# A change to a kernel

A Trainium2 kernel in raw Bass. Each change is traced through the code before it is run; then its result is given, and at the end why.

## The inputs

From the reference program:

~~~python
kernel_name = 'mk_adaln_d1_jaxref_r8_c929d4'
~~~

The reference program's inputs, by name, type and shape:

~~~text
L0_attn_x: float32 [16, 256, 128]
L0_attn_ln1_w: float32 [128]
L0_attn_Wq: float32 [128, 128]
L0_attn_Wk: float32 [128, 128]
L0_attn_Wv: float32 [128, 128]
L0_attn_rel_bias: float32 [32, 16]
L0_attn_scale: float32 [16]
L0_attn_Wo: float32 [128, 128]
L0_attn_ln2_w: float32 [128]
L0_attn_W1: float32 [128, 512]
L0_attn_W2: float32 [512, 128]
L0_ffn_gate_w: float32 [32, 128]
L0_ffn_w1: float32 [32, 128, 96]
L0_ffn_w3: float32 [32, 128, 96]
L0_ffn_w2: float32 [32, 96, 128]
L0_ffn_e_bias: float32 [32]
L0_c: float32 [16, 128]
L0_wmod: float32 [128, 768]
~~~

## The kernel

This version passes the check below. Parts that the changes do not touch are left out, as marked.

~~~python
from contextlib import ExitStack
import numpy as np
import concourse.bass as bass
from concourse import mybir
ALU = mybir.AluOpType
ACT = mybir.ActivationFunctionType
F32 = mybir.dt.float32
BF16 = mybir.dt.bfloat16
I32 = mybir.dt.int32
U32 = mybir.dt.uint32
AX_X = mybir.AxisListType.X
RMAX = bass.bass_isa.ReduceOp.max
P = 128
NB, SEQ, D = 16, 256, 128
TPB = SEQ // P
NT = NB * TPB
H, HD = 16, 8
HID = 512
NBUCKET, MAXDIST = 32, 128
NE, TOPK, INNER = 32, 4, 96
# ... lines 21 to 28 left out
DW = 144
YROWS = NT * P * TOPK
REGION = NB * SEQ + P
DUMMY = NE * REGION
XTILES = NT * TOPK + NE
XG = 4
XSTEPS = XTILES // XG
GROUP = 4
NPAIR = NB // 2
S_A, S_B = 0, 2
# ... lines 39 to 50 left out
def build(nc, x, ln1_w, Wq, Wk, Wv, rel_bias, scale, Wo, ln2_w, W1, W2, gate_w, w1, w3, w2, e_bias, c, wmod,
          onehot, out):
    ctx = ExitStack()
    with ctx:
        def sb(name, shape, dt=F32):
            return ctx.enter_context(nc.sbuf_tensor(name, shape, dt))
        def sem(name):
            return ctx.enter_context(nc.semaphore(name))
        def dram(name, shape):
            return nc.dram_tensor(name, shape, F32, kind="Internal").ap()
        mod_rows = dram("mod_rows", (NB, 6 * D))
# ... lines 62 to 65 left out
        ident = sb("ident", [P, P])
# ... lines 67 to 70 left out
        ones = sb("ones", [P, 1])
# ... lines 72 to 92 left out
        moda = mod_flat[:, 0:NB * 2 * D].rearrange("p (b m d) -> p b m d", b=NB, m=2)
        wm = mod_flat[:, NB * 2 * D:NB * 2 * D + 6 * D]
        X = sb("X", [P, NT, D])
        Y = sb("Y", [P, NT, D])
# ... lines 97 to 100 left out
        stats = sb("stats", [P, NT, 6])
        mean = sb("mean", [P, NT])
        var = sb("var", [P, NT])
        rstd = sb("rstd", [P, NT])
        st1 = sb("st1", [P, NT])
        st2 = sb("st2", [P, NT])
# ... lines 107 to 117 left out
        QKT = sb("QKT", [P, GROUP * TPB * TOPK * DW])
        QM = [QKT[:, i * (QH + 1) * SEQ:i * (QH + 1) * SEQ + QH * SEQ].rearrange("p (j t) -> p j t", j=QH)
              for i in range(2)]
        KT = [QKT[:, i * (QH + 1) * SEQ + QH * SEQ:(i + 1) * (QH + 1) * SEQ] for i in range(2)]
        V = [sb(f"V{i}", [P, TPB, H, 32]) for i in range(2)]
# ... lines 123 to 140 left out
        mrow = hid_flat[1][0:NB, 0:6 * D].rearrange("b (m d) -> b m d", m=6)
        mtmp = hid_flat[1][0:NB, 6 * D:8 * D].rearrange("b (m d) -> b m d", m=2)
        oneh = hid_flat[0][0:NBUCKET, 0:RL]
        drow = hid_flat[0][0:H, RL:2 * RL]
        h2_flat = [QKT[:, i * TPB * TOPK * DW:(i + 1) * TPB * TOPK * DW] for i in range(GROUP)]
# ... lines 146 to 164 left out
        place_no = sb("place_no", [P, NT * TOPK])
# ... lines 166 to 175 left out
        pad_row = sb("pad_row", [P, DW])
# ... lines 177 to 182 left out
        xgT = [V[1][:, i, :, :].rearrange("p h s -> p (h s)") for i in range(2)]
# ... lines 184 to 191 left out
        acc = [V[0][:, :, :, :].rearrange("p t h s -> p (t h s)")[:, i * SEQ:(i + 1) * SEQ].rearrange(
            "p (t d) -> p t d", t=TPB) for i in range(4)]
        def summed_on_pe(b):
# ... lines 195 to 201 stand in the diff
            qn_done qkt_done
            qkt_act qkt_dve qk_done l_ready g_max g_in g_dve exp_done pv_done yt_ready o2_done o3_done o4_done
            ynt_ready o5_done y_ready
# ... lines 205 to 212 left out
        def at(b, *batches):
            return isinstance(b, int) and b in batches
        def bank(b, n=512, m=0):
            return PS[:, b, m:m + n]
# ... lines 217 to 229 left out
        def settle(eng):
            eng.sem_inc(s["settled"], 1)
        class Steps:
            def __init__(self, eng, name, start=0, alone=False):
                self.eng, self.sem, self.n, self.at, self.alone = eng, s[name], start, 0, alone
# ... lines 235 to 238 left out
            def wait(self):
                self.eng.wait_ge(self.sem, self.at + self.n)
                if self.alone:
                    settle(self.eng)
# ... lines 243 to 259 left out
        def mean_var(dve, step, n=NT, mean=mean, var=var, tmp=rstd, st1=st1, st2=st2):
# ... lines 261 to 269 left out
        def load_many(engine, table, at, top, n=8):
            return nc.values_load_multi_w_load_instructions(
                table[:, bass.ds(at, n)], engines=[engine], min_val=0, max_val=top,
                skip_runtime_bounds_check_because="every entry is clamped where the table is made")[1]
        def row_stats(dve, step, src):
            for n in range(NT):
# ... lines 276 to 282 left out
        def _(sp):
            sp.dma_start(csb[:, :], c).then_inc(s["ld_c"], 16)
            sp.dma_start(wm, wmod).then_inc(s["ld_wm"], 16)
            sp.dma_start(relb[:, :], rel_bias).then_inc(s["ld_b"], 16)
            sp.dma_start(oneh[:, :], onehot).then_inc(s["ld_b"], 16)
            sp.dma_start(scol[:, :], scale.rearrange("(h a) -> h a", a=1)).then_inc(s["ld_b"], 16)
            sp.dma_start(srep[:, :], scale.rearrange("(h a b) -> h a b", a=1, b=1).to_broadcast([H, HD, 1])
                         ).then_inc(s["ld_b"], 16)
# ... lines 291 to 304 stand in the diff
                             bass.AP(dist_row.tensor, j * RL, [[0, P], [QH * RL, QH], [1, RL]])
                             ).then_inc(s[f"rep_dist{j}"], 16)
            def skew(j):
                sp.wait_ge(s[f"rep_dist{j}"], 16)
                heads = BIAS[:, 2 * j:2 * j + 2, :].rearrange("p u (i w) -> p (u i) w", w=HW)
                for first, w in ((0, SEQ), (SEQ, P)):
                    src = bass.AP(dist_rep.tensor, j * P * RL + P, [[RL - 1, P], [QH * P * RL, QH], [1, w]])
# ... lines 312 to 321 stand in the diff
            skew(3)
            for dst, src in (*((wo[g * QH * HD:(g + 1) * QH * HD, :], Wo.rearrange("(c g d) n -> g c d n", c=QH, g=QH)[g])
# ... lines 324 to 326 left out
                             (ebias[:, :], e_bias.rearrange("(a e) -> a e", a=1).to_broadcast([P, NE])),
                             (w2e[:, :, :], w2.rearrange("e i d -> i e d"))):
                sp.dma_start(dst, src).then_inc(s["ld_v"], 16)
            sp.wait_ge(s["zero_ready"], 1)
            sp.dma_start(bass.AP(xs.tensor, 0, [[DW, P], [REGION * DW, NE + 1], [1, DW]]),
                         pad_row[:, :].unsqueeze(1).to_broadcast([P, NE + 1, DW])).then_inc(s["zero_done"], 16)
            sp.wait_ge(s["h_ready"], NB)
            sp.dma_start(modb[:, :, :, :].rearrange("p b m d -> p b (m d)"),
                         bass.AP(mod_rows.tensor, 2 * D, [[0, P], [6 * D, NB], [1, 4 * D]])).then_inc(s["ld_mod"], 16)
            sp.wait_ge(s["l_ready"], NB * UNITS + 2)
            w13v = w13.rearrange("p (e g i) -> p e g i", e=NE, g=2)
            sp.dma_start(w13v[:, :, 0, :], w1.rearrange("e d i -> d e i")).then_inc(s["ld_e"], 16)
            sp.dma_start(w13v[:, :, 1, :], w3.rearrange("e d i -> d e i")).then_inc(s["ld_e"], 16)
            sp.wait_ge(s["t_ready"], 1)
# ... lines 341 to 343 left out
            def load_pair(rows, buf):
                for j in range(2 * XG):
                    sp.dma_start(xg[buf + j // XG][:, j % XG, :],
                                 xs[bass.ds(rows[j], P), :]).then_inc(s[f"x_rows{buf + j // XG}"], 16)
            first, second = rows_at(0), rows_at(2)
            sp.wait_ge(s["scat0"], 16 * NT * TOPK // 2)
            sp.wait_ge(s["scat1"], 16 * NT * TOPK // 2)
            load_pair(first, 0)
            load_pair(second, 2)
            with sp.Fori(0, XSTEPS // 4 - 1) as four:
                i = four * 4
                for pair in range(2):
                    rows = rows_at(i + 2 * pair + 4)
                    sp.wait_ge(s["xt_ev"], i + 2 * pair + 2 + 2)
                    load_pair(rows, 2 * pair)
            for par in range(2):
                sp.wait_ge(s[f"yst{par}"], 16 * XG * XSTEPS // 2)
            ysv = ys[0:YROWS, :].rearrange("(b p t k) d -> b p (t k d)", b=NB, t=TPB, p=P)
            for b in range(NB):
                r = b % len(G)
                if b >= len(G):
                    sp.wait_ge(s[f"g_free{r}"], 1)
                sp.dma_start(G[r].rearrange("p t k d -> p (t k d)"), ysv[b]).then_inc(s[f"g_rows{r}"], 16)
# ... lines 367 to 372 stand in the diff
            st(pool.memset(rest[:, :], 1.0))
            st.wait()
            for m in (ident, identb):
# ... lines 376 to 378 left out
            pool.affine_select(out=tri[:, :], in_=tri[:, :], compare_op=ALU.is_ge, fill=0.0, base=-1,
                               pattern=[[1, P]], channel_multiplier=-1)
# ... lines 381 to 387 stand in the diff
            pool.iota(place_no[:, :], [[P * TPB * TOPK, NB], [1, TPB * TOPK]], base=0, channel_multiplier=TPB * TOPK,
# ... lines 389 to 400 stand in the diff
            nqk = 2 * TPB * H
            STEPS_N = 15
            def scale_h(b, par):
                pool.wait_ge(s["xh_ready"], b + 1)
                settle(pool)
                pool.tensor_tensor(HB[par][:, :, :], XH[:, :, :], moda[:, bass.ds(b, 1), 1, :].to_broadcast([P, TPB, D]),
                                   ALU.mult).then_inc(s["h_scaled"], 1)
            def shift_h(b, par):
                pool.wait_ge(s["h_scaled"], b + 1)
                settle(pool)
                pool.tensor_tensor(HB[par][:, :, :], HB[par][:, :, :],
                                   moda[:, bass.ds(b, 1), 0, :].to_broadcast([P, TPB, D]), ALU.add).then_inc(s["h_ready"], 1)
            def keep_h(b, par):
                pool.wait_ge(s["h_ready"], b + 1)
                settle(pool)
                pool.tensor_copy(tok(Y, b, 0, TPB), HB[par][:, :, :]).then_inc(s["h_kept"], 1)
            def h_rows(b, par):
                if b >= 2:
                    pool.wait_ge(s["hT_ready"], b - 1)
                    settle(pool)
# ... lines 421 to 423 left out
            def squares(b, par):
                pool.wait_ge(s["raw_done"], b + 1)
                settle(pool)
                qk = RAW[par][:, :, 0:2 * D].rearrange("p t (q d) -> p t q d", q=2)
                pool.tensor_tensor(sq[:, :].rearrange("p (q t d) -> p t q d", q=2, t=TPB), qk, qk,
                                   ALU.mult).then_inc(s["sq_done"], 1)
            def norms(b, hb=None, par=None):
                step = Steps(pool, "pool_n", alone=True)
                step.at = (b - 1) * STEPS_N
                pool.wait_ge(s["ss_ready"], b + 1)
                settle(pool)
                step(pool.tensor_scalar(em[:, :], arg[:, nqk:], KQ_EPS, None, ALU.mult))
                step.wait()
                step(pool.tensor_tensor(arg[:, 0:nqk].rearrange("p (q t h) -> p q t h", q=2, t=TPB),
                                        nt1[:, 0:nqk].rearrange("p (q t h) -> p q t h", q=2, t=TPB),
                                        em[:, :].unsqueeze(1).unsqueeze(3).to_broadcast([P, 2, TPB, H]), ALU.add))
# ... lines 440 to 460 left out
            def values(b, par):
                pool.wait_ge(s["rs_done"], b + 1)
                if not at(b, 0):
                    pool.wait_ge(s["pv_done"], (b - 1) * 4 + 2)
                settle(pool)
                for t in range(TPB):
                    last = pool.tensor_scalar(V[par][:, t, :, 0:HD].rearrange("p (g c) d -> p c g d", c=QH),
                                              RAW[par][:, t, 2 * D:3 * D].rearrange("p (c g d) -> p c g d", c=QH, g=QH),
                                              rs[:, nqk + t:nqk + t + 1], None, ALU.mult)
                last.then_inc(s["v_ready"], 1)
            def row_max(b, units):
                with pool.If(big == 1):
                    for u in units:
                        pool.wait_ge(s["g_in"], b * UNITS + u + 1)
                        settle(pool)
                        pool.partition_all_reduce(LM[:, :], L[u % 2][:, :], P, RMAX).then_inc(s["g_max"], 1)
            def sequence(b, par, left=NB):
# ... lines 478 to 481 left out
                if left >= 2:
                    squares(b + 2, par)
                    if left >= 4:
                        pool.wait_ge(s["hT_ready"], b + 3)
                        settle(pool)
                        norms(b + 2, b + 4, par)
# ... lines 488 to 501 stand in the diff
            pool.wait_ge(s["flag_ready"], 1)
            big = pool.value_load(flagi[0:1, 0:1], min_val=0, max_val=1)
            pool.wait_ge(s["ld_moda"], 16)
            settle(pool)
# ... lines 506 to 512 left out
            def scatter(g, first=False):
                for j in range(GROUP):
# ... lines 515 to 517 left out
                    settle(pool)
# ... lines 519 to 524 left out
                    if not first or j > 0:
# ... lines 526 to 529 left out
            scatter(0, first=True)
            with pool.Fori(1, NB // GROUP) as g:
                scatter(g)
            def y_rows(i, par):
                pool.wait_ge(s["y_ev"], i + 1 + 2)
                settle(pool)
# ... lines 536 to 543 left out
        def _(act):
            xv = x.rearrange("b (t p) d -> p (b t) d", p=P)
            act.dma_start(X[:, 0:8, :], xv[:, 0:8, :]).then_inc(s["ld_x0"], 16)
# ... lines 547 to 554 stand in the diff
                    act.wait_ge(s["qkv_done"], b - 1)
                act.activation(hT[par][:, :], bank(CTX, SEQ), ACT.Copy)
                for t in range(TPB):
                    last = act.activation(hsq[:, t, :], HB[par][:, t, :], ACT.Square, accum_out=ssq[par][:, t:t + 1])
                last.then_inc(s["hT_ready"], 1)
            def raw(b, par):
                act.wait_ge(s["qkv_done"], b + 1)
                act.activation(RAW[par][:, :, :], PS[:, PRE:PRE + TPB, 0:3 * D], ACT.Copy).then_inc(s["raw_done"], 1)
            def qk_heads(b, par):
                act.wait_ge(s["qkt_done"], 2 * b + 1)
                act.activation(KT[par], bank(PRE, SEQ, SEQ), ACT.Copy)
                for j in range(2):
                    last = act.activation(QM[par][:, j, 0:SEQ - 1], bank(PRE, SEQ - 1, 1), ACT.Identity,
# ... lines 568 to 574 left out
            def context(b, half):
                act.wait_ge(s["pv_done"], b * 4 + 2 * half + 2 + 2)
                if half == 0 and not at(b, 0):
                    act.wait_ge(s["o2_done"], b)
                v = bank(CTX + half).rearrange("p (g t) -> p g t", t=SEQ)
                act.activation(YT[:, 2 * half:2 * half + 2, 1:SEQ], v[:, :, 0:SEQ - 1], ACT.Copy)
                act.activation(YT[:, 2 * half:2 * half + 2, 0:1], v[:, :, SEQ - 1:SEQ], ACT.Copy
                               ).then_inc(s["yt_ready"], 1)
            def yn_T(b):
                act.wait_ge(s["o4_done"], b + 1)
                act.activation(YNT[:, :], bank(CTX + 1, SEQ), ACT.Copy).then_inc(s["ynt_ready"], 1)
            def sequence(b, par, first=False, left=NB):
                exp(b, 0)
                exp(b, 1)
                if not first:
# ... lines 590 to 599 left out
                if not first:
# ... lines 601 to 609 left out
            act.wait_ge(s["ss_ready"], 1)
# ... lines 611 to 614 left out
            sequence(0, 0, first=True)
# ... lines 616 to 623 left out
            def stage(b, n):
                act.wait_ge(s["y_ready"], b + 1)
                if not at(b, 0, 1):
                    act.wait_ge(s["z_done"], b)
                act.activation(YS[n % 2], tok(Y, b, 0, TPB), ACT.Copy).then_inc(s["ys_staged"], 1)
            def m_evac(b, n):
                act.wait_ge(s["m_t"], b + 1)
                act.activation(mT[n % 2], bank(0, SEQ), ACT.Copy).then_inc(s["m_tev"], 1)
# ... lines 632 to 635 left out
            def normal(b, n, k):
                act.wait_ge(s["ln_ready"], k + 1)
                act.wait_ge(s["h2_free"], b + 1)
                for t in range(TPB):
                    c_ = (n % 2) * TPB + t
                    last = act.activation(H2[n][:, t, :], tok1(X, b, t), ACT.Identity, bias=nmr_g[:, c_:c_ + 1],
                                          scale=rstd_g[:, c_:c_ + 1])
                last.then_inc(s["xn_ready"], 1)
            def routed(b, n):
                act.wait_ge(s["r_t"], b + 1)
                act.activation(H2T[n % 2], bank(4, SEQ), ACT.Copy).then_inc(s["r_tev"], 1)
# ... lines 647 to 649 left out
                act.activation(ROWS[n][:, :, 1:TOPK, 0:D], H2[n].unsqueeze(2).to_broadcast([P, TPB, TOPK - 1, D]),
                               ACT.Copy)
                act.activation(ROWS[n][:, :, :, D + 1], place_no[:, bass.ds(b * TPB * TOPK, TPB * TOPK)]
                               .rearrange("p (t k) -> p t k", t=TPB), ACT.Copy).then_inc(s["h2_copies"], 1)
# ... lines 654 to 680 left out
            def a_T(i, par):
                act.wait_ge(s["at_pe"], i + 1)
                act.wait_ge(s["y_pe"], i + 1)
                act.activation(aT[par][0:INNER, :], PS[0:INNER, 2 + 2 * par, :], ACT.Copy).then_inc(s["at_act"], 1)
# ... lines 685 to 696 left out
            for b in range(NB):
                act.wait_ge(s["acc_ready"], b + 1)
                act.dma_start(outv[:, b * TPB:(b + 1) * TPB, :], tok(X, b, 0, TPB)).then_inc(s[f"ost{b % 4}"], 16)
# ... lines 700 to 702 left out
        def _(pe):
            pe.sem_inc(s["pv_done"], 2)
            pe.wait_ge(s["ident_ready"], 1)
            pe.wait_ge(s["sc_dve"], 1)
            pe.transpose(bank(0, NB), cth[:, :], ident[0:NB, 0:NB]).then_inc(s["sc_pe"], 1)
            pe.wait_ge(s["sc_dve"], 2)
# ... lines 709 to 719 stand in the diff
                    pe.wait_ge(s["hT_ready"], b)
                if not at(b, 0, 1, 2):
                    pe.wait_ge(s["yt_ready"], 2 * (b - 3) + 1)
                for t in range(TPB):
                    last = pe.transpose(bank(CTX, P, t * P), HB[par][:, t, :], ident[:, :])
                last.then_inc(s["xt_done"], 1)
            def qkv(b, par):
                pe.wait_ge(s["hT_ready"], b + 1)
                if at(b, 1):
                    pe.wait_ge(s["raw_done"], 1)
                elif not at(b, 0):
# ... lines 731 to 735 left out
            def qk_T(b, raws):
                pe.wait_ge(s["qn_done"], b + 1)
                pe.wait_ge(s["raw_done"], raws)
                for qk in range(2):
                    for t in range(TPB):
                        last = pe.transpose(bank(PRE, P, qk * SEQ + t * P), QKN[:, (qk * TPB + t) * P:(qk * TPB + t + 1) * P],
                                            ident[:, :])
                last.then_inc(s["qkt_done"], 1)
                for t in range(TPB):
                    last = pe.transpose(bank(PRE + 1, P, t * P), QKN[:, t * P:(t + 1) * P], ident[:, :])
# ... lines 746 to 762 left out
            def products(b, par, g, h_done=None):
                pe.wait_ge(s["exp_done"], b * UNITS + 2 * g + 2 + 2)
                if g == 0:
                    pe.wait_ge(s["v_ready"], b + 1)
                    pe.wait_ge(s["hT_ready"], h_done)
                    if not at(b, 0):
                        pe.wait_ge(s["yt_ready"], 2 * b - 1)
                if g == 2 and not at(b, 0):
                    pe.wait_ge(s["y_ready"], b)
                dst = bank(CTX + g // 2, SEQ, (g % 2) * SEQ)
                for j in range(4):
                    h, pr = 4 * g + j, PR[(2 * g + j // 2) % 4]
                    o = dst[32 * j:32 * j + 32, :]
                    pe.matmul(o, V[par][:, 0, h, :], pr[:, (j % 2) * HW:(j % 2) * HW + SEQ],
                              start=True, stop=False, skip_group_check=True)
                for j in range(4):
                    h, pr = 4 * g + j, PR[(2 * g + j // 2) % 4]
                    o = dst[32 * j:32 * j + 32, :]
                    last = pe.matmul(o[:, P:SEQ], V[par][:, 1, h, :], pr[:, (j % 2) * HW + SEQ:(j % 2 + 1) * HW],
                                     start=False, stop=True, skip_group_check=True)
                last.then_inc(s["pv_done"], 1)
            def ctx_T(b, heads=None):
# ... lines 785 to 788 left out
                for t in range(TPB):
                    for g in range(H // 4):
                        last = pe.transpose(bank(PRE + t, P, g * P), YT[:, g, t * P:(t + 1) * P], ident[:, :])
                last.then_inc(s["o2_done"], 1)
            def yn_T(b):
                pe.wait_ge(s["o3_done"], b + 1)
                for t in range(TPB):
                    last = pe.transpose(bank(CTX + 1, P, t * P), YN[:, t, :], ident[:, :])
# ... lines 797 to 802 left out
            def sequence(b, par, first=False, left=NB):
                if not first:
# ... lines 805 to 813 left out
                if not first:
                    ctx_T(b - 1, b + 2 if left >= 1 else NB)
                pair(b, par, 3)
                if not first:
# ... lines 818 to 820 left out
                if not first:
                    y_out(b - 1)
                if left >= 1:
# ... lines 824 to 829 stand in the diff
            h_T(2, 0)
            qk_T(0, 2)
            pair(0, 0, 0)
            sequence(0, 0, first=True)
# ... lines 834 to 846 left out
            def m_transposes(b, n):
                pe.wait_ge(s["ys_staged"], b + 1)
                for t in range(TPB):
                    last = pe.transpose(bank(0, P, t * P), YS[n % 2][:, t, :], ident[:, :])
# ... lines 851 to 865 left out
            def logits(b, n):
                pe.wait_ge(s["h2_ready"], b + 1)
                for t in range(TPB):
                    last = pe.transpose(bank(4, P, t * P), H2[n][:, t, :], ident[:, :])
# ... lines 870 to 875 left out
            def count(at, left, right, start=False):
                for k in range(TOPK):
                    last = pe.matmul(bank(6, NE, at * NE), left[:, :], right[:, k, :], start=start and k == 0, stop=True,
# ... lines 879 to 883 left out
            def ranks(b, n):
                pe.wait_ge(s["r_mask"], b + 1)
                if not at(b, 0):
                    all_before(n + 1)
                    count(1, rest, OH[(n + 1) % 2][:, 1, :, :])
                count(0, tri, OH[n % 2][:, 0, :, :], start=at(b, 0))
# ... lines 890 to 916 left out
            for j in range(4):
                last = pe.matmul(PS[0:1, 1, j * P:(j + 1) * P], tv[:, j:j + 1], ident[:, :], start=True, stop=True)
            last.then_inc(s["tv_pe"], 1)
            for j in range(2):
                last = pe.matmul(bank(0, P, j * P), skip[:, j:j + 1].to_broadcast([P, P]), ident[:, :], start=True, stop=True)
# ... lines 922 to 927 left out
            def rows_T(i, buf, turn):
                pe.wait_ge(s[f"x_rows{buf}"], 16 * XG * (turn + 1))
                for j in range(XG):
                    last = pe.transpose(bank(buf % 2, P, j * P), xg[buf][:, j, 0:P], ident[:, :])
                last.then_inc(s["xt_pe"], 1)
            def gate_up(i, par, experts):
                pe.wait_ge(s["xt_ev"], i + 1 + 2)
                pe.wait_ge(s["at_act"], i + 1)
                settle(pe)
# ... lines 937 to 941 left out
            def a_T(i, par):
                pe.wait_ge(s["a_dve"], i + 1 + 2)
                for j in range(XG):
                    last = pe.transpose(PS[0:INNER, 2 + 2 * par, j * P:(j + 1) * P], aa[par][:, j * INNER:(j + 1) * INNER],
                                        ident[:, :])
                last.then_inc(s["at_pe"], 1)
            def down(i, par, experts):
                pe.wait_ge(s["at_act"], i + 1 + 2)
                pe.wait_ge(s["y_ev"], i + 1)
                settle(pe)
# ... lines 952 to 958 left out
            def eight_steps(i, turn, now=None, ahead=None, left=XSTEPS):
                first = now is not None
                if first:
# ... lines 962 to 966 left out
                for n in range(8):
# ... lines 968 to 973 left out
                    if not first or n > 0:
# ... lines 975 to 990 left out
            for b in range(NB):
                if summed_on_pe(b):
# ... lines 993 to 996 left out
                    for k in range(TOPK):
                        last = pe.matmul(bank(n % 4, SEQ), ident[:, :], G[r][:, :, k, :], start=(k == 0), stop=(k == TOPK - 1))
# ... lines 999 to 1004 left out
        def _(dve):
# ... lines 1006 to 1011 left out
            def layer_stats(first, n):
                for i in range(first, first + n):
                    last = dve.bn_stats(stats[:, i, :], X[:, i, :])
                st(last)
            def layer_roots(first, n):
                r = slice(first, first + n)
                st.wait()
                st(dve.tensor_tensor(st1[:, r], stats[:, r, 1], stats[:, r, 4], ALU.add))
                st(dve.tensor_tensor(st2[:, r], stats[:, r, 1], stats[:, r, 4], ALU.subtract))
                st(dve.tensor_tensor(rstd[:, r], stats[:, r, 2], stats[:, r, 5], ALU.add))
                st.wait()
                st(dve.tensor_scalar(mean[:, r], st1[:, r], 0.5, None, ALU.mult))
                st(dve.scalar_tensor_tensor(st2[:, r], st2[:, r], 0.25, st2[:, r], ALU.mult, ALU.mult))
                st.wait()
                st(dve.scalar_tensor_tensor(var[:, r], rstd[:, r], 1.0 / D, st2[:, r], ALU.mult, ALU.add))
                st.wait()
                st(dve.tensor_scalar(var[:, r], var[:, r], LN_EPS, None, ALU.add))
                st.wait()
                rsqrt(dve, st, rstd[:, r], var[:, r], st1[:, r], st2[:, r])
                st.wait()
            nqk = 2 * TPB * H
            def x_hat(b):
                if not at(b, 0):
                    dve.wait_ge(s["h_scaled"], b)
                for t in range(TPB):
                    last = dve.tensor_scalar(XH[:, t, :], tok1(X, b, t), mean[:, bass.ds(b * TPB + t, 1)],
                                              rstd[:, bass.ds(b * TPB + t, 1)], ALU.subtract, ALU.mult)
                last.then_inc(s["xh_ready"], 1)
            def sums(b, par):
                dve.wait_ge(s["sq_done"], b + 1)
                dve.tensor_reduce(nt1[:, 0:nqk], sq[:, :].rearrange("p (n d) -> p n d", d=HD), AX_X, ALU.add)
                dve.tensor_scalar(arg[:, nqk:], ssq[par][:, :], 1.0 / D, RMS_EPS, ALU.mult, ALU.add
                                  ).then_inc(s["ss_ready"], 1)
            def normalize_qk(b, par):
                dve.wait_ge(s["rs_done"], b + 1)
                for t in range(TPB):
                    last = dve.tensor_tensor(
                        QKN[:, :].rearrange("p (q t h d) -> p q t h d", q=2, t=TPB, h=H)[:, :, t, :, :],
                        RAW[par][:, t, 0:2 * D].rearrange("p (q h d) -> p q h d", q=2, h=H),
                        rs[:, 0:nqk].rearrange("p (q t h) -> p q t h", q=2, t=TPB)[:, :, t, :].unsqueeze(3)
                        .to_broadcast([P, 2, H, HD]), ALU.mult)
                last.then_inc(s["qn_done"], 1)
            def q_heads(b, par):
                dve.wait_ge(s["qkt_done"], 2 * b + 2)
                dve.tensor_tensor(QM[par][:, 2:QH, 0:SEQ - 1],
                                  bank(PRE + 1, SEQ - 1, 1).unsqueeze(1).to_broadcast([P, QH - 2, SEQ - 1]),
                                  hmask[:, 2:QH].unsqueeze(2).to_broadcast([P, QH - 2, SEQ - 1]), ALU.mult
                                  ).then_inc(s["qkt_dve"], 1)
            def add(b, u):
                dve.wait_ge(s["qk_done"], b * UNITS + u + 1)
                dve.wait_ge(s["exp_done"], b * UNITS + u + 1)
                settle(dve)
                at = S_A if u % 2 == 0 else S_B
                def plus_bias():
                    return dve.tensor_tensor(L[u % 2][:, :].rearrange("p (j w) -> p j w", j=2), PS[:, at:at + 2, 0:HW],
# ... lines 1067 to 1078 left out
            def normalize(b):
# ... lines 1080 to 1083 left out
                dve.tensor_tensor(YN[:, :, :].rearrange("p t (h d) -> p t h d", d=HD), v[:, :, :, 0:HD],
                                  rden[:, :, :].unsqueeze(3).to_broadcast([P, TPB, H, HD]), ALU.mult).then_inc(s["o3_done"], 1)
            def y_rows(b):
# ... lines 1087 to 1093 left out
                if at(b, NB - 1):
# ... lines 1095 to 1101 left out
            def sequence(b, par, first=False, left=NB):
                if first:
# ... lines 1104 to 1106 left out
                if left >= 1:
                    normalize_qk(b + 1, 1 - par)
                if first:
# ... lines 1110 to 1115 stand in the diff
                    q_heads(b + 1, 1 - par)
                if first:
                    zero_bias(2)
                add(b, 4)
                add(b, 5)
                if not first:
                    normalize(b - 1)
                if first:
# ... lines 1124 to 1126 left out
                if left >= 5:
                    x_hat(b + 5)
                if not first:
                    y_rows(b - 1)
            dve.memset(drow[:, 0:P], MASKED).then_inc(s["dr_dve"], 1)
            dve.wait_ge(s["sc_act"], 1)
            st(dve.tensor_scalar(cth[:, :], cth[:, :], 0.5, 0.5, ALU.mult, ALU.add))
            st.wait()
            dve.tensor_tensor(cth[:, :], cth[:, :], csb[:, :], ALU.mult).then_inc(s["sc_dve"], 1)
            dve.wait_ge(s["sc_pe"], 1)
            dve.tensor_copy(scT[:, :], bank(0, NB)).then_inc(s["sc_dve"], 1)
            dve.wait_ge(s["ld_x0"], 16)
            layer_stats(0, 8)
            dve.wait_ge(s["md_pe"], 1)
            dve.tensor_copy(mrow[:, 0:4, :].rearrange("b m d -> b (m d)"), PS[0:NB, 2, :])
            st(dve.tensor_copy(mrow[:, 4:6, :].rearrange("b m d -> b (m d)"), PS[0:NB, 1, 0:2 * D]))
# ... lines 1143 to 1164 stand in the diff
            st(dve.tensor_reduce(hmask[:, :], head_of[:, :].rearrange("p (c j) -> p j c", j=QH), AX_X, ALU.add))
            st.wait()
# ... lines 1167 to 1173 stand in the diff
            st.wait()
            st(dve.tensor_tensor(flagf[0:H, 2:3], flagf[0:H, 0:1], flagf[0:H, 1:2], ALU.add))
            st.wait()
# ... lines 1177 to 1182 left out
            st(dve.tensor_reduce(flagf[0:1, 3:4], nt2[0:1, 0:32], AX_X, ALU.max))
            st.wait()
            st(dve.tensor_scalar(flagf[0:1, 3:4], flagf[0:1, 3:4], SAFE, -1.0, ALU.is_le, ALU.mult))
# ... lines 1186 to 1193 stand in the diff
            st.wait()
            st(dve.tensor_tensor(arg[:, 0:nqk].rearrange("p (q t h) -> p q t h", q=2, t=TPB),
                                 nt1[:, 0:nqk].rearrange("p (q t h) -> p q t h", q=2, t=TPB),
                                 em[:, :].unsqueeze(1).unsqueeze(3).to_broadcast([P, 2, TPB, H]), ALU.add))
            st.wait()
            rsqrt(dve, st, rs[:, :], arg[:, :], nt1[:, :], nt2[:, :])
            st.wait()
            dve.sem_inc(s["rs_done"], 1)
# ... lines 1202 to 1210 stand in the diff
            dve.wait_ge(s["ld_v"], 16 * 9)
            dve.tensor_scalar(w1s[:, :], w1s[:, :], ln2[:, 0:1], None, ALU.mult).then_inc(s["w1_scaled"], 1)
            with dve.Fori(0, 5) as two:
# ... lines 1214 to 1229 left out
            dve.wait_ge(s["ld_mod"], 16)
            STEPS_M, STEPS_R, STEPS_G = 4, 11, 17
            def mlp_out(b, n, j):
                step = Steps(dve, "m_s")
                step.at = b * STEPS_M
# ... lines 1235 to 1240 left out
                step(dve.tensor_tensor(zt[:, :, :], zt[:, :, :], modb[:, bass.ds(b, 1), 0, :].to_broadcast([P, TPB, D]),
                                       ALU.mult))
                step.wait()
                step(dve.tensor_tensor(tok(X, b, 0, TPB), tok(X, b, 0, TPB), zt[:, :, :], ALU.add))
                step.wait()
                settle(dve)
                for t in range(TPB):
                    step(dve.bn_stats(stats[:, j * TPB + t, :], tok1(X, b, t)))
                step.wait()
                assert step.n == STEPS_M, step.n
            def group_stats(g, n):
                step = Steps(dve, "rg_s")
                step.at = g * STEPS_G
# ... lines 1254 to 1262 left out
            def modulated(b, n):
                step = Steps(dve, "h_s")
                step.at = b
                dve.wait_ge(s["xn_ready"], b + 1)
                step(dve.tensor_tensor(H2[n], H2[n], modb[:, bass.ds(b, 1), 2, :].to_broadcast([P, TPB, D]), ALU.mult))
                step.wait()
                dve.tensor_tensor(H2[n], H2[n], modb[:, bass.ds(b, 1), 1, :].to_broadcast([P, TPB, D]),
# ... lines 1270 to 1272 left out
            def pick(b, j):
                step = Steps(dve, "rt_s")
                step.at = b * STEPS_R
# ... lines 1276 to 1278 left out
                step(dve.tensor_tensor(sel[:, :, :], score[:, :, :], ebias[:, :].unsqueeze(1).to_broadcast([P, TPB, NE]), ALU.add))
                step.wait()
                settle(dve)
# ... lines 1282 to 1285 left out
                settle(dve)
# ... lines 1287 to 1292 left out
                dve.tensor_tensor(OH[j % 2][:, :, :, :].rearrange("p t k e -> p (t k) e"),
                                  iota_e[:, :].unsqueeze(1).to_broadcast([P, TPB * TOPK, NE]),
                                  ids.unsqueeze(2).to_broadcast([P, TPB * TOPK, NE]), ALU.is_equal
                                  ).then_inc(s["r_mask"], 1)
                dve.wait_ge(s["r_mask"], b + 1)
                step(dve.tensor_tensor(OHT[:, :, :, :], OH[j % 2][:, :, :, :],
                                       score[:, :, :].unsqueeze(2).to_broadcast([P, TPB, TOPK, NE]), ALU.mult))
# ... lines 1300 to 1306 left out
                dve.tensor_tensor(ROWS[j][:, :, :, D],
                                  rk[:, :].rearrange("p (t k) -> p t k", t=TPB),
                                  wsum[:, :].unsqueeze(2).to_broadcast([P, TPB, TOPK]), ALU.mult)
                assert step.n == STEPS_R - 2, step.n
            def place(b, j):
                step = Steps(dve, "rt_s", start=STEPS_R - 2)
                step.at = b * STEPS_R
                dve.wait_ge(s["r_rank"], b + 1)
                step(dve.tensor_tensor(OHT[:, :, :, :], OH[j % 2][:, :, :, :],
                                       bank(6, TPB * NE).rearrange("p (t e) -> p t e", t=TPB).unsqueeze(2)
                                       .to_broadcast([P, TPB, TOPK, NE]), ALU.mult))
# ... lines 1318 to 1358 left out
            st(dve.tensor_tensor(ge2[:, :, :], ge[:, :, :], ntile[:, :].unsqueeze(1).to_broadcast([P, 2, NE]), ALU.mult))
# ... lines 1360 to 1386 left out
            def rows_ev(i, par, buf, first=False):
                dve.wait_ge(s["xt_pe"], i + 1)
                if not first:
# ... lines 1390 to 1400 left out
            def y_evac(i, par, buf, turns=None):
# ... lines 1402 to 1404 left out
                dve.tensor_tensor(yo[par].rearrange("p (j d) -> p j d", j=XG),
                                  bank(6 + par).rearrange("p (j d) -> p j d", j=XG),
                                  tag[buf][:, :, 0:1].to_broadcast([P, XG, D]), ALU.mult)
                dve.tensor_tensor(yidx[par][:, :], tag[buf][:, :, 1], twice[:, bass.ds(i * XG, XG)], ALU.max
                                  ).then_inc(s["y_ev"], 1)
            def step(i, n, turns, left=XSTEPS):
                if left >= 1:
                    act_mul(i + 1, (n + 1) % 2)
                if left >= 2:
                    rows_ev(i + 2, n % 2, (n + 2) % 4, first=at(i, 0, 1))
                if not at(i, 0):
                    y_evac(i - 1, (n + 1) % 2, (n + 3) % 4, None if at(i, 1, 2) else turns)
# ... lines 1417 to 1429 left out
            for b in range(NB):
                r, o = b % len(G), acc[b % 4]
                if summed_on_pe(b):
                    dve.wait_ge(s["ks_pe"], n + 1)
                    dve.tensor_tensor(o, bank(n % 4, SEQ).rearrange("p (t d) -> p t d", t=TPB),
                                      modb[:, b:b + 1, 3, :].to_broadcast([P, TPB, D]), ALU.mult).then_inc(s["acc_s"], 1)
                    n += 1
                    dve.wait_ge(s["acc_s"], n)
                else:
# ... lines 1439 to 1446 left out
                    dve.tensor_tensor(o, o, modb[:, b:b + 1, 3, :].to_broadcast([P, TPB, D]), ALU.mult).then_inc(s["sum_s"], 1)
                    m += 1
                    dve.wait_ge(s["sum_s"], 3 * m)
                dve.tensor_tensor(tok(X, b, 0, TPB), tok(X, b, 0, TPB), o, ALU.add).then_inc(s["acc_ready"], 1)
# ... lines 1451 to 1470 left out
~~~

## The check

Each version is built for the chip and then run in the instruction-level simulator with its race detector on. The run must end, and the outputs must be finite and agree with the reference within bounds. A version can fail by a data race, a semaphore race, a deadlock, NaN or inf, wrong values, a read of memory that it has not written, or a refusal by the build. The simulator fills memory that was never written with NaN and refuses most reads of bytes that still belong to an earlier tile.

## Change 1, to the kernel above

~~~diff
--- before.py
+++ after.py
@@ -195,7 +195,7 @@
             return b % 3 != 2
         PS = ctx.enter_context(nc.psum_tensor("PS", [P, 8, 512], F32))
         names = """ld_c ld_wm ident_ready ld_x0 ld_x ld_w ld_v ld_b ld_e pool_c pool_s pool_n
-            sc_act sc_dve sc_pe md_pe md_dve wr_mod ld_moda0 ld_moda ld_mod gt_pe gt_dve dr_pe dr_dve wr_dist
+            sc_act sc_dve sc_pe md_pe md_cc md_sp md_dve pad_zero v_zero ld_moda01 wr_mod ld_moda ld_mod gt_pe gt_dve dr_pe dr_dve wr_dist
             rep_dist0 rep_dist1 rep_dist2 rep_dist3 ld_bias0 ld_bias1 ld_bias2 ld_bias3 bias0
             dve_s flag_ready hm_ready
             xh_ready h_scaled h_ready h_kept xt_done hT_ready qkv_done raw_done sq_done ss_ready rs_done v_ready
@@ -291,14 +291,13 @@
             for dst, src in ((wqkv[:, 0:D], Wq), (wqkv[:, D:2 * D], Wk), (wqkv[:, 2 * D:], Wv),
                              (ln1[:, :], ln1_w.rearrange("(p a) -> p a", a=1)), (gate[:, :], gate_w)):
                 sp.dma_start(dst, src).then_inc(s["ld_w"], 16)
-            sp.wait_ge(s["md_dve"], 1)
-            sp.dma_start(mod_rows, mrow[:, :, :].rearrange("b m d -> b (m d)")).then_inc(s["wr_mod"], 16)
+            xv = x.rearrange("b (t p) d -> p (b t) d", p=P)
+            for i in range(1, 4):
+                sp.dma_start(X[:, i * 8:(i + 1) * 8, :], xv[:, i * 8:(i + 1) * 8, :]).then_inc(s["ld_x"], 16)
             sp.wait_ge(s["dr_dve"], 2)
             sp.dma_start(dist_row, drow[:, :]).then_inc(s["wr_dist"], 16)
-            sp.wait_ge(s["wr_mod"], 16)
             def rows_of_mod(first, n):
                 return bass.AP(mod_rows.tensor, first * 6 * D, [[0, P], [6 * D, n], [1, 2 * D]])
-            sp.dma_start(moda[:, 0:4, :, :].rearrange("p b m d -> p b (m d)"), rows_of_mod(0, 4)).then_inc(s["ld_moda0"], 16)
             sp.wait_ge(s["wr_dist"], 16)
             def replicate(j):
                 sp.dma_start(dist_rep[j::QH, :, :].rearrange("h p l -> p h l"),
@@ -312,10 +311,13 @@
                     sp.dma_start(heads[:, :, first:first + w], src).then_inc(s[f"ld_bias{j}"], 16)
             replicate(0)
             replicate(1)
+            sp.wait_ge(s["md_dve"], 1)
+            sp.dma_start(mod_rows, mrow[:, :, :].rearrange("b m d -> b (m d)")).then_inc(s["wr_mod"], 16)
             skew(0)
             replicate(2)
             replicate(3)
             skew(1)
+            sp.wait_ge(s["wr_mod"], 16)
             sp.dma_start(moda[:, 4:NB, :, :].rearrange("p b m d -> p b (m d)"), rows_of_mod(4, NB - 4)
                          ).then_inc(s["ld_moda"], 16)
             skew(2)
@@ -367,6 +369,7 @@
         @block.gpsimd
         def _(pool):
             st = Steps(pool, "pool_s")
+            pool.memset(pad_row[:, :], 0.0).then_inc(s["pad_zero"], 1)
             st(pool.memset(ident[:, :], 0.0))
             st(pool.memset(identb[:, :], 0.0))
             st(pool.memset(tri[:, :], 1.0))
@@ -381,7 +384,6 @@
             pool.affine_select(out=rest[:, :], in_=rest[:, :], compare_op=ALU.is_ge, fill=0.0, base=0,
                                pattern=[[-1, P]], channel_multiplier=1)
             pool.memset(onesb[:, :], 1.0)
-            pool.memset(ones[:, :], 1.0)
             pool.memset(onesf[:, :], 1.0)
             pool.iota(iota_e[:, :], [[1, NE]], base=0, channel_multiplier=0, allow_small_or_imprecise_dtypes=True)
             pool.iota(tile_no[:, :], [[P, 2]], base=0, channel_multiplier=1, allow_small_or_imprecise_dtypes=True)
@@ -389,12 +391,13 @@
                       allow_small_or_imprecise_dtypes=True)
             pool.iota(pad_no[:, :], [[0, 1]], base=4 * YROWS, channel_multiplier=0, allow_small_or_imprecise_dtypes=True)
             pool.iota(slot_no[:, :], [[P, 2 * P]], base=YROWS, channel_multiplier=1, allow_small_or_imprecise_dtypes=True)
-            pool.memset(QKT[:, :], 0.0)
-            pool.memset(V[0][:, :, :, :], 0.0)
-            pool.memset(pad_row[:, :], 0.0)
-            st(pool.memset(V[1][:, :, :, :], 0.0))
-            st.wait()
+            st(pool.memset(ones[:, :], 1.0))
+            st.wait()
+            pool.wait_ge(s["pad_zero"], 1)
+            settle(pool)
             pool.tensor_copy(pad_row[:, D + 1:D + 2], pad_no[:, :]).then_inc(s["zero_ready"], 1)
+            pool.wait_ge(s["v_zero"], 1)
+            settle(pool)
             for v in V:
                 last = pool.memset(v[:, :, :, HD:HD + 1], 1.0)
             last.then_inc(s["pool_c"], 1)
@@ -488,14 +491,18 @@
                     else:
                         norms(b + 2)
                 row_max(b, range(4, UNITS))
-            pool.wait_ge(s["ld_moda0"], 16)
+            pool.wait_ge(s["ld_moda01"], 1)
             settle(pool)
             h_rows(0, 0)
             h_rows(1, 1)
+            pool.wait_ge(s["ld_moda01"], 2)
+            settle(pool)
             squares(0, 0)
             h_rows(2, 0)
+            pool.wait_ge(s["ss_ready"], 1)
+            settle(pool)
+            squares(1, 1)
             values(0, 0)
-            squares(1, 1)
             pool.wait_ge(s["hT_ready"], 2)
             settle(pool)
             norms(1, 3, 1)
@@ -547,8 +554,17 @@
             act.sem_inc(s["exp_done"], 2)
             act.wait_ge(s["ld_c"], 16)
             act.activation(cth[:, :], csb[:, :], ACT.Tanh, scale=0.5).then_inc(s["sc_act"], 1)
-            for i in range(1, 4):
-                act.dma_start(X[:, i * 8:(i + 1) * 8, :], xv[:, i * 8:(i + 1) * 8, :]).then_inc(s["ld_x"], 16)
+            act.wait_ge(s["pad_zero"], 1)
+            def zero(flat):
+                return act.activation(flat.rearrange("p (n d) -> p n d", d=D),
+                                      pad_row[:, 0:D].unsqueeze(1).to_broadcast([P, flat.shape[1] // D, D]), ACT.Copy)
+            zero(QKT[:, :])
+            zero(V[0][:, :, :, :].rearrange("p t h s -> p (t h s)"))
+            zero(V[1][:, :, :, :].rearrange("p t h s -> p (t h s)")).then_inc(s["v_zero"], 1)
+            for i in range(2):
+                act.wait_ge(s["md_sp"], i + 1)
+                act.activation(moda[:, 2 * i:2 * i + 2, :, :].rearrange("p b m d -> p (b m d)"), bank(2 - i), ACT.Copy
+                               ).then_inc(s["ld_moda01"], 1)
             def make_hT(b, par):
                 act.wait_ge(s["xt_done"], b + 1)
                 if not at(b, 0, 1):
@@ -709,11 +725,18 @@
             pe.wait_ge(s["ld_wm"], 16)
             pe.matmul(PS[0:NB, 2, :], scT[:, :], wm[:, 0:4 * D], start=True, stop=True)
             pe.matmul(PS[0:NB, 1, 0:2 * D], scT[:, :], wm[:, 4 * D:6 * D], start=True, stop=True).then_inc(s["md_pe"], 1)
+            pe.wait_ge(s["md_cc"], 1)
+            def spread(i):
+                for b in range(2 * i, 2 * i + 2):
+                    last = pe.matmul(bank(2 - i, 2 * D, (b - 2 * i) * 2 * D), ident[0:NB, b:b + 1].to_broadcast([NB, P]),
+                                     mrow[:, 0:2, :].rearrange("b m d -> b (m d)"), start=True, stop=True)
+                last.then_inc(s["md_sp"], 1)
+            spread(0)
             pe.wait_ge(s["ld_b"], 64)
             pe.matmul(PS[0:H, 3, 0:RL], relb[:, :], oneh[:, :], start=True, stop=True).then_inc(s["dr_pe"], 1)
+            spread(1)
             pe.wait_ge(s["ld_w"], 16 * 5)
             pe.transpose(bank(4, NE), gate[:, :], ident[0:NE, 0:NE]).then_inc(s["gt_pe"], 1)
-            pe.wait_ge(s["gt_dve"], 1)
             def h_T(b, par):
                 pe.wait_ge(s["h_ready"], b + 1)
                 if not at(b, 0):
@@ -824,6 +847,7 @@
                     pair(b + 1, 1 - par, 0)
                 products(b, par, 2)
             h_T(0, 0)
+            pe.wait_ge(s["gt_dve"], 1)
             qkv(0, 0)
             h_T(1, 1)
             qkv(1, 1)
@@ -1110,6 +1134,9 @@
                     zero_bias(1)
                 add(b, 2)
                 add(b, 3)
+                if first:
+                    layer_roots(8, NT - 8)
+                    x_hat(4)
                 if left >= 2:
                     sums(b + 2, par)
                 if left >= 1:
@@ -1143,22 +1170,23 @@
             st.wait()
             gg = mrow[:, 2:6:3, :]
             cc = mrow[:, 1:5:3, :]
-            st(dve.scalar_tensor_tensor(mtmp[:, :, :], gg, -1.0, gg, ALU.mult, ALU.max))
-            st.wait()
-            st(dve.tensor_scalar(mtmp[:, :, :], mtmp[:, :, :], 0.25, None, ALU.max))
-            st(dve.tensor_scalar(gg, gg, 0.0, 2.0, ALU.is_ge, ALU.mult))
-            st(dve.tensor_scalar(cc, cc, 1.0, None, ALU.add))
-            st.wait()
-            dve.scalar_tensor_tensor(gg, gg, -1.0, mtmp[:, :, :], ALU.add, ALU.mult).then_inc(s["md_dve"], 1)
+            dve.tensor_scalar(cc, cc, 1.0, None, ALU.add).then_inc(s["md_cc"], 1)
+            layer_roots(0, 8)
             dve.wait_ge(s["dr_pe"], 1)
             dve.wait_ge(s["ld_b"], 64)
             dve.tensor_scalar(drow[:, P:], PS[0:H, 3, P:RL], scol[:, 0:1], None, ALU.mult).then_inc(s["dr_dve"], 1)
-            layer_roots(0, 8)
             x_hat(0)
             dve.wait_ge(s["ld_w"], 16 * 5)
             dve.wait_ge(s["gt_pe"], 1)
             dve.tensor_scalar(wqkv[:, :], wqkv[:, :], ln1[:, 0:1], None, ALU.mult)
             dve.tensor_copy(gateT[:, :], bank(4, NE)).then_inc(s["gt_dve"], 1)
+            x_hat(1)
+            st(dve.scalar_tensor_tensor(mtmp[:, :, :], gg, -1.0, gg, ALU.mult, ALU.max))
+            st.wait()
+            st(dve.tensor_scalar(mtmp[:, :, :], mtmp[:, :, :], 0.25, None, ALU.max))
+            st(dve.tensor_scalar(gg, gg, 0.0, 2.0, ALU.is_ge, ALU.mult))
+            st.wait()
+            dve.scalar_tensor_tensor(gg, gg, -1.0, mtmp[:, :, :], ALU.add, ALU.mult).then_inc(s["md_dve"], 1)
             dve.wait_ge(s["ident_ready"], 1)
             st(dve.tensor_reduce(head_of[:, :], ident[:, :].rearrange("p (h d) -> p h d", h=H), AX_X, ALU.add))
             st.wait()
@@ -1167,7 +1195,6 @@
             st(dve.tensor_scalar(hmask[:, :], hmask[:, :], srep[:, 0:1], None, ALU.mult))
             st.wait()
             dve.sem_inc(s["hm_ready"], 1)
-            x_hat(1)
             dve.wait_ge(s["dr_dve"], 2)
             st(dve.tensor_reduce(flagf[0:H, 0:1], drow[:, P:], AX_X, ALU.max, apply_absolute_value=True))
             st(dve.scalar_tensor_tensor(flagf[0:H, 1:2], scol[:, :], -1.0, scol[:, :], ALU.mult, ALU.max))
@@ -1186,8 +1213,6 @@
             st.wait()
             dve.tensor_scalar(flagi[0:1, 0:1], flagf[0:1, 3:4], 1.0, None, ALU.add).then_inc(s["flag_ready"], 1)
             x_hat(2)
-            dve.wait_ge(s["ld_x"], 48)
-            layer_stats(8, NT - 8)
             sums(0, 0)
             dve.wait_ge(s["ss_ready"], 1)
             st(dve.tensor_scalar(em[:, :], arg[:, nqk:], KQ_EPS, None, ALU.mult))
@@ -1202,9 +1227,9 @@
             normalize_qk(0, 0)
             sums(1, 1)
             x_hat(3)
-            layer_roots(8, NT - 8)
             q_heads(0, 0)
-            x_hat(4)
+            dve.wait_ge(s["ld_x"], 48)
+            layer_stats(8, NT - 8)
             dve.wait_ge(s["flag_ready"], 1)
             big = dve.value_load(flagi[0:1, 0:1], min_val=0, max_val=1)
             sequence(0, 0, first=True)
~~~

### Trace

**Step 1. Hunks in order.**
- Names: `ld_moda0` goes. `md_cc md_sp pad_zero v_zero ld_moda01` come.
- SP, first hunk: three `X` loads (tiles 8 to 31, `ld_x`) move here. The early `mod_rows` store, its wait and the DMA of `moda` batches 0 to 3 go.
- SP, second hunk: the `mod_rows` store follows `replicate(1)`, and `wr_mod` is waited on after `skew(1)`.
- Pool, setup: `pad_row` is zeroed first (`pad_zero`), `ones` later. The memsets of `QKT` and `V` go, and a `v_zero` wait comes.
- Pool, start of attention: waits on `ld_moda01` 1 and 2, a wait on `ss_ready` 1, and `squares(1, 1)` before `values(0, 0)`.
- ACT: zeroes `QKT`, `V[0]`, `V[1]`, then copies banks 2 and 1 into `moda` batches 0 to 3.
- PE: `spread(0)` and `spread(1)` write banks 2 and 1. The `gt_dve` wait moves behind `h_T(0, 0)`.
- DVE: `md_cc` after the `cc` add. The `gg` work, `layer_roots(0, 8)`, `x_hat(1)`, `layer_stats(8, 24)`, `layer_roots(8, 24)` and `x_hat(4)` move.

**Step 2. Values of the spread.** For i=0, b=0 and 1 go to bank 2, columns 0:256 and 256:512. For i=1, b=2 and 3 go to bank 1. `ident[0:NB, b:b+1].to_broadcast([NB, P])` is a [16,128] stationary operand, nonzero on partition b alone, so each output partition gets row b of `mrow[:, 0:2, :]`. That is shift and 1+scale, the 2*D values the old DMA took. ACT writes 2·2·128 = 512 elements from a 512-element bank. Both matmul operands start at partition 0 in SBUF, and the output is PSUM fp32. The second `start=True` in a bank clears only bits, and the first product needs no further accumulation. Values agree.

**Step 3. Is `mrow` complete and free of writers when PE reads it?** PE waits on `md_cc`, which follows both copies out of PSUM and `cc` + 1 on the FIFO Vector queue. Later DVE writes are `gg` (m=2, 5) and `mtmp` (columns 768:1024). PE reads m=0, 1, so the bytes are disjoint. The store waits on `md_dve`, after the last `gg` write.

**Step 4. Bank conflicts.** DVE's reads of banks 2 and 1 precede `md_cc`. ACT reads bank 2 after `md_sp` 1, while PE writes banks 3 and 1 and DVE reads 3. ACT reads bank 1 after `md_sp` 2, while PE writes bank 4. The next score writes to banks 0 to 3 come after `qk_T(0, 2)`, which needs `qn_done`. Behind that stand `rs_done`, `sq_done` and Pool's wait on `ld_moda01` 2. The values of PRE and CTX are left out. The gate transpose in bank 4 is followed by `h_T(0, 0)` in CTX before the `gt_dve` wait, and `qkv(0, 0)` still waits for it. With score banks 0 to 3, PRE would be 4 and 5 and CTX 6 and 7, though no printed line fixes this.

**Step 5. Zeroing on ACT.** `QKT` is 4·2·4·144 = 4608 = 36·128 wide and each `V` is 1024 = 8·128, so nothing is truncated. The source is `pad_row[:, 0:128]`, zero after `pad_zero`. Pool's later write is column 129, outside the source. Pool writes the ones column of `V` only after `v_zero`. ACT's own `KT` and `QM` writes wait on `qkt_done`, whose chain leads back to Pool's wait on `v_zero`. DVE's `q_heads` waits on `qkt_done`, which depends on ACT's `hT_ready`, issued after the zeroing. The `zero_ready` copy waits on `pad_zero`, and the iota `pad_no` is covered by `st(pool.memset(ones...))` and `st.wait()`.

**Step 6. Deadlock in the prologue.** ACT needs `pad_zero` (Pool's first instruction) and then `md_sp` 1 and 2. PE needs `md_cc`, then `ld_b` 64. DVE reaches `md_cc` after `md_pe` and `ld_x0`. `x_hat(1)` waits on `h_scaled` 1: Pool needs `v_zero`, `ld_moda01` 1 and `xh_ready` 1, all produced earlier. SP waits on `dr_dve` 2, then `md_dve`, and nothing before those on DVE waits on SP's later work. No cycle appears.

**Step 7. `moda` readers.** Batches 0 and 1 are scaled after `ld_moda01` 1, batch 2 after 2, and batch 3 inside `norms(1, 3, 1)`. Batch 4 comes after `ld_moda` 16. DMA batches 4 to 15 and ACT batches 0 to 3 are disjoint.

**Step 8. `x_hat(4)` moved into `sequence(0)`.** It needs mean and rstd of tiles 8 and 9. `layer_stats(8, 24)` runs after `ld_x` 48, and `layer_roots(8, 24)` immediately precedes it. It waits on `h_scaled` 4, made in `norms(1, 3, 1)`. DVE's earlier `normalize_qk(1)` already needed `rs_done` 2 from there, and `x_hat(3)` precedes. The consumer is Pool's `norms(2, 4, 0)`, which first waits on `ss_ready` 3, from `sums(2)`, issued after `x_hat(4)`. No cycle forms. The `st` count is advanced in a sequence unrolled once.

**Step 9. `squares(1, 1)` before `values(0, 0)`.** Does it overwrite `sq` while `sums(0)` reads? Pool waits on `ss_ready` 1, attached to the instruction behind the reduce in DVE's FIFO. That closes `sq`. `rs` is rewritten by `norms(1)`, behind `values(0)` on Pool, after `ss_ready` 2, which follows `normalize_qk(0, 0)`.

**Step 10. `RAW[0]`.** `values(0, 0)` reads it and `raw(2, 0)` on ACT rewrites it, waiting only on `qkv_done` 3. Before, `values(0)` stood ahead of `squares(1)`, hence ahead of `sums(1, 1)` and `q_heads(0)`. Now `sq_done` 2 no longer implies it. Remaining order could come from `products(0, ., 0)`, which waits on `v_ready` 1, or from `normalize_qk(1)`, whose `rs_done` 2 follows `values(0)` on Pool. Where `qkv(2)` stands relative to these is in lines left out. This one stays open.

**Step 11. `mrow` lifetime.** `hid_flat[1]` now has to hold the rows until the later store. Its allocation is left out. If it is the MLP hidden buffer alone, its first overwrite is far behind `wr_mod`. The printed lines show no early writer.

**Step 12. Weighing.** The printed lines show no certain fault. The riskiest new access is the read of `RAW[0]` by `values(0, 0)` against `raw(2)`. The candidate closing line is `pe.wait_ge(s["v_ready"], b + 1)` in `products`, if it precedes `qkv(2)`. A second, smaller risk is an alias of `hid_flat[1]`. The forecast is a pass, with a data race as the alternative.

Verdict before the run: it passes the check (chance of passing: 66 in 100).

### Result

The version failed with a data race.

~~~text
RaceCondition: Single-core race (core 0)
WRITE(RAW0) without proper synchronization with prior op READ(RAW0) which is Pool instruction #37, but this WRITE is only synchronized with Pool instructions through #36.
Prior Instruction I-466 :  PL TensorScalarPtr out=[dt.float32@V0_set:[[1024, 128], [32, 4], [128, 4], [1, 8]]] in=[dt.float32@RAW0_set+256:[[768, 128], [1, 128]], dt.float32@rs_set+64:[[66, 128], [1, 1]]] op0=AluOpType.mult reverse0=False op1=AluOpType.bypass reverse1=False apply_transpose=False is_tensor_scalar_addr=False is_scalar_tensor_tensor=False is_tensor_tensor_scan=False negate_second_output=False 
Current Instruction I-1745 : ACT Activation wait:S[qkv_done]>=3 out=[dt.float32@RAW0_set:[[768, 128], [1, 768]]] in=[dt.float32@PS_set+2048:[[4096, 128], [512, 2], [1, 384]], 0, 1, 0] func=ActivationFunctionType.Copy  update:S[raw_done]++1
~~~

## Trying a fix

Step 10 left this open: Pool instruction #37, the `RAW0` read for t=0 in `values(0, 0)`, is unordered with ACT's `raw(2, 0)`, whose ordering reaches only #36. `squares(1, 1)` no longer follows it. The writer must wait on `v_ready` 1, which keeps the new Pool order.

~~~diff
--- before.py
+++ after.py
@@ -575,4 +575,6 @@
                 last.then_inc(s["hT_ready"], 1)
             def raw(b, par):
+                if at(b, 2):
+                    act.wait_ge(s["v_ready"], 1)
                 act.wait_ge(s["qkv_done"], b + 1)
                 act.activation(RAW[par][:, :, :], PS[:, PRE:PRE + TPB, 0:3 * D], ACT.Copy).then_inc(s["raw_done"], 1)
~~~

`v_ready` 1 is attached to the last multiply of `values(0, 0)`, so both reads of `RAW[0]` precede the write. Pool reaches it through `rs_done` 1, `raw_done` 2 and `ss_ready` 1, none of which needs `raw(2, 0)`, so no cycle appears. Later batches keep their old Pool order. The main risk is a second race from the moved DVE or ACT work, hidden until now by this one. Chance of passing: 80 in 100.

The patched version passed the check.

The run confirms that the added wait closes the race and that no later one shows in the simulator; the patched version was not run on a chip. It cures the fault at the rewrite that raced and keeps Pool's new order. It gives up one overlap: ACT's copy for batch 2, and all that follows in its queue, must now wait for the last multiply of batch 0's values. No other printed place needs the same mend. ACT's order around `raw(2, 0)` is in lines left out, so it is the run, not the printed code alone, that shows the wait closes no cycle.

## Why change 1 failed

Before the change, `values(0, 0)` stood ahead of `squares(1, 1)` on Pool's FIFO queue. The chain from `sq_done` 2 through `sums(1, 1)`, and likely `q_heads(0, 0)`, the PE work behind it and `qkv(2)`, carried the reads with it. Part of the PE chain is not printed.

The deciding rule is the Trainium skill's, on its page "Trainium Architecture — The Big Picture": engines run in parallel and synchronize only through semaphores. A chip could therefore overwrite batch 0's values with batch 2's before Pool reads them.

The trace in hindsight. Step 10 found the exact pair and the lost link ("`sq_done` 2 no longer implies it"), then left it open, and step 12 forecast a pass. It leaned on two possible closers, `v_ready` in `products` and `rs_done` 2 in `normalize_qk(1)`, without a line putting either ahead of `qkv(2)`. The failing run shows that neither orders the write.

What was printed pointed the other way. The printed wait in `raw` is on `qkv_done` alone, `values` signals only `v_ready`, and the diff moves the read behind the one Pool increment that DVE's `sums(1, 1)` consumes. An open pair whose known order had just been removed deserved more weight than "The printed lines show no certain fault".

Step 9 closed `sq` and `rs` for the same swap correctly, but the added `ss_ready` wait that it relies on protects `sq`, not `RAW[0]`. The second risk in step 12, an alias of `hid_flat[1]`, is not borne out: the patched version leaves that placement as it is and passes.

To carry over. When two instructions swap places on one queue, list every buffer whose reuse was ordered only through the later one's semaphore. Here, moving `squares` ahead of `values` left the `RAW[0]` reads outside the chain that releases the next writer.
